# A change to a kernel

A Trainium2 kernel in Tile for eight cores. Each change is traced through the code before it is run; then its result is given, and at the end why.

## The inputs

From the reference program:

~~~python
kernel_name = 'mk_conv_seq_d2_conv_nchw512_r2_19dfc5'
~~~

The reference program's inputs, by name, type and shape, before any split over the cores:

~~~text
x: bfloat16 [16, 256, 32, 32]
L0_conv_gn_w: bfloat16 [256]
L0_conv_gn_b: bfloat16 [256]
L0_conv_qkv_w: bfloat16 [768, 256]
L0_conv_qkv_b: bfloat16 [768]
L0_conv_proj_w: bfloat16 [256, 256]
L0_conv_proj_b: bfloat16 [256]
L1_conv_router_w: bfloat16 [8, 256]
L1_conv_router_b: bfloat16 [8]
L1_conv_w1: bfloat16 [8, 64, 256, 1, 1]
L1_conv_w2: bfloat16 [8, 64, 64, 3, 3]
L1_conv_w3: bfloat16 [8, 256, 64, 1, 1]
L1_conv_g1: bfloat16 [64]
L1_conv_b1: bfloat16 [64]
L1_conv_m1: bfloat16 [64]
L1_conv_v1: bfloat16 [64]
L1_conv_g2: bfloat16 [64]
L1_conv_b2: bfloat16 [64]
L1_conv_m2: bfloat16 [64]
L1_conv_v2: bfloat16 [64]
L1_conv_g3: bfloat16 [256]
L1_conv_b3: bfloat16 [256]
L1_conv_m3: bfloat16 [256]
L1_conv_v3: bfloat16 [256]
~~~

## The kernel

This version passes the check below.

~~~python
import numpy as np
from concourse import mybir, bass
from concourse.libnrt import (PhysicalAddress, get_dma_mask_from_physical,
                              logical_to_physical_core_id)
DT = mybir.dt.bfloat16
F32 = mybir.dt.float32
ALU = mybir.AluOpType
ACT = mybir.ActivationFunctionType
ET = mybir.EngineType
def input_shard_spec():
    return {"x": (("core_a", "core_b", "hbm"), None, None, None)}
def phys_of(logical, node):
    return PhysicalAddress.from_phys(
        logical_to_physical_core_id(logical, node, trn_type="TRN2"), node_id=node)
class Kern:
    def __init__(self, tc, ins, outs):
        self.tc, self.nc, self.ins, self.out = tc, tc.nc, ins, outs[0]
    def evac(self, eng, out, in_, bias=None, relu=False, accum=None):
        nc = self.nc
        if eng == "a":
            func = ACT.Relu if relu else (ACT.Identity if bias is not None else ACT.Copy)
            kw = {}
            if bias is not None:
                kw["bias"] = bias
            if accum is not None:
                kw["accum_out"] = accum
            nc.scalar.activation(out, in_, func, **kw)
        else:
            if bias is None:
                nc.vector.tensor_copy(out, in_)
            elif relu:
                nc.vector.tensor_scalar(out, in_, bias, 0.0, ALU.add, ALU.max)
            elif accum is not None:
                nc.vector.tensor_scalar(out, in_, bias, None, ALU.add, ALU.add, accum_out=accum)
            else:
                nc.vector.tensor_scalar(out, in_, bias, None, ALU.add)
    def setup(self):
        nc, ins, cp, wp = self.nc, self.ins, self.const, self.work
        x = ins["x"]
        self.x = [cp.tile([128, 2, 1024], DT, name=f"x{i}") for i in range(2)]
        xq = [nc.sync, nc.scalar]
        for t in range(2):
            xq[t].dma_start(out=self.x[0][:, t], in_=x[0, t * 128:(t + 1) * 128].rearrange("p h w -> p (h w)"))
        eye = nc.inline_tensor(np.eye(128, dtype=np.float32), name="c_eye")
        d64 = (np.arange(128)[:, None] % 64 == np.arange(128)[None, :] % 64).astype(np.float32)
        bd = (np.arange(128)[:, None] // 8 == np.arange(128)[None, :] // 8).astype(np.float32) / 8.0
        d64t = nc.inline_tensor(d64, name="c_d64")
        bdt = nc.inline_tensor(bd, name="c_bd")
        self.ident = cp.tile([128, 128], DT, name="ident")
        self.d64 = cp.tile([128, 128], DT, name="d64")
        self.bd = cp.tile([128, 128], F32, name="bd")
        va = cp.tile([16, 128], DT, name="va")
        vb = cp.tile([64, 128], DT, name="vb")
        qw = cp.tile([128, 6, 256], DT, name="qw")
        warm = cp.tile([128, 512], DT, name="warm")
        nc.vector.memset(warm[:], 0.0)
        nc.gpsimd.dma_start(self.ident[:], eye[:])
        nc.sync.dma_start(out=qw[:], in_=ins["L0_conv_qkv_w"].rearrange("(k p) c -> p k c", p=128))
        nc.sync.dma_start(out=self.bd[:], in_=bdt[:])
        nc.sync.dma_start(out=va[0:2], in_=ins["L0_conv_gn_w"].rearrange("(k c) -> k c", c=128))
        nc.sync.dma_start(out=va[2:4], in_=ins["L0_conv_gn_b"].rearrange("(k c) -> k c", c=128))
        nc.sync.dma_start(out=va[4:10], in_=ins["L0_conv_qkv_b"].rearrange("(k c) -> k c", c=128))
        nc.sync.dma_start(out=va[10:12], in_=ins["L0_conv_proj_b"].rearrange("(k c) -> k c", c=128))
        nc.sync.dma_start(out=self.x[1][:], in_=x[1].rearrange("(t p) h w -> p t (h w)", p=128))
        nc.gpsimd.dma_start(self.d64[:], d64t[:])
        self.pw = pw = cp.tile([128, 2, 256], DT, name="pw")
        nc.sync.dma_start(out=pw[:], in_=ins["L0_conv_proj_w"].rearrange("(k p) c -> p k c", p=128))
        r = 0
        for n in ("g3", "b3", "m3", "v3"):
            nc.sync.dma_start(out=vb[r:r + 2], in_=ins["L1_conv_" + n].rearrange("(k c) -> k c", c=128))
            r += 2
        for n in ("g1", "b1", "m1", "v1", "g2", "b2", "m2", "v2"):
            for h in range(2):
                nc.sync.dma_start(out=vb[r:r + 1, h * 64:(h + 1) * 64], in_=ins["L1_conv_" + n].rearrange("(k c) -> k c", k=1))
            r += 1
        for t in range(2):
            nc.sync.dma_start(out=vb[r:r + 8], in_=ins["L1_conv_router_w"][:, t * 128:(t + 1) * 128])
            r += 8
        nvb = r
        rb = cp.tile([1, 8], DT, name="rb")
        nc.sync.dma_start(out=rb[:], in_=ins["L1_conv_router_b"].rearrange("(k c) -> k c", k=1))
        w1r = cp.tile([128, 4, 256], DT, name="w1r")
        w2r = cp.tile([128, 4, 576], DT, name="w2r")
        w3r = cp.tile([128, 8, 2, 64], DT, name="w3r")
        for t in range(2):
            nc.sync.dma_start(out=w3r[:, :, t], in_=ins["L1_conv_w3"][:, t * 128:(t + 1) * 128].rearrange("e p i a b -> p e (i a b)"))
        nc.sync.dma_start(out=w1r[:], in_=ins["L1_conv_w1"].rearrange("(k e) o i a b -> (e o) k (i a b)", e=2))
        nc.sync.dma_start(out=w2r[:], in_=ins["L1_conv_w2"].rearrange("(k e) o i a b -> (e o) k (i a b)", e=2))
        self.onesf = cp.tile([128, 128], F32, name="onesf")
        nc.gpsimd.memset(self.onesf[:], 1.0)
        self.onesb = cp.tile([128, 1], DT, name="onesb")
        nc.gpsimd.memset(self.onesb[:], 1.0)
        self.mhalf = cp.tile([128, 8], F32, name="mhalf")
        nc.gpsimd.memset(self.mhalf[:], -0.5)
        self.v = {i: wp.tile([128, 8, 4, 65], DT, name="v", bufs=2) for i in range(2)}
        for i in range(2):
            nc.gpsimd.memset(self.v[i][:, :, :, 64:65], 1.0)
        def warmup(n, rhs):
            ps = self.psM.tile([128, 512], F32, name="M", tag="M")
            for _ in range(n):
                nc.tensor.matmul(ps[:], warm[:, 0:128], rhs, start=True, stop=True)
        warmup(11, warm[:])
        x0 = self.x[0]
        mv = self.mv[0]
        junk = wp.tile([128, 1024], DT, name="junk")
        nc.scalar.activation(junk[:], x0[:, 1], ACT.Copy, scale=1.0 / 1024, accum_out=mv[:, 1, 0:1])
        nc.scalar.activation(junk[:], x0[:, 1], ACT.Square, scale=1.0 / 32, accum_out=mv[:, 1, 1:2])
        self.gn_stats(0, (0,))
        wT_ps = [self.psS.tile([128, 1024], DT, name="S", tag="S") for _ in range(2)]
        self.wT = [cp.tile([128, 768], DT, name=f"wT{t}") for t in range(2)]
        for t in range(2):
            for k in range(6):
                nc.tensor.transpose(wT_ps[t][:, k * 128:(k + 1) * 128], qw[:, k, t * 128:(t + 1) * 128], self.ident[:])
            if t == 0:
                g = self.gn_groups(0)
        self.evac("a", self.wT[0][:], wT_ps[0][:, 0:768])
        va_ps = self.psM.tile([128, 16], DT, name="M", tag="M")
        nc.tensor.transpose(va_ps[:, 0:12], va[0:12], self.ident[0:12, 0:12])
        warmup(6, warm[:])
        rstd = self.gn_rstd(g)
        self.vA = cp.tile([128, 12], F32, name="vA")
        self.evac("v", self.vA[:], va_ps[:, 0:12])
        self.evac("a", self.wT[1][:], wT_ps[1][:, 0:768])
        self.gn_apply(0, g, rstd)
        self.late = (pw, vb, nvb, rb, w1r, w2r, w3r)
    def late_small(self):
        nc, cp = self.nc, self.const
        pw, vb, nvb, rb, w1r, w2r, w3r = self.late
        vps = self.psM.tile([128, 64], DT, name="M", tag="M")
        nc.tensor.transpose(vps[:, 0:nvb], vb[0:nvb], self.ident[0:nvb, 0:nvb])
        vB = cp.tile([128, 64], F32, name="vB")
        self.evac("v", vB[:, 0:nvb], vps[:, 0:nvb])
        self.rwT = vB[:, 16:32].rearrange("p (k e) -> p k e", k=2)
        self.rwb = cp.tile([128, 2, 8], DT, name="rwb")
        nc.gpsimd.tensor_copy(self.rwb[:], self.rwT)
        gv = cp.tile([128, 4, 4], F32, name="gv")
        for i in range(4):
            nc.gpsimd.tensor_copy(gv[:, i, 0:2], vB[:, 2 * i:2 * i + 2])
            nc.gpsimd.tensor_copy(gv[:, i, 2:3], vB[:, 8 + i:9 + i])
            nc.gpsimd.tensor_copy(gv[:, i, 3:4], vB[:, 12 + i:13 + i])
        sc = cp.tile([128, 4], F32, name="bnsc")
        self.bnt = cp.tile([128, 4], F32, name="bnt")
        nc.gpsimd.tensor_scalar(sc[:], gv[:, 3], 1.0, 1e-5, ALU.mult, ALU.add)
        nc.gpsimd.tensor_tensor(sc[:], sc[:], self.mhalf[:, 0:4], ALU.pow)
        nc.gpsimd.tensor_mul(sc[:], sc[:], gv[:, 0])
        nc.gpsimd.tensor_mul(self.bnt[:], sc[:], gv[:, 2])
        nc.gpsimd.tensor_sub(self.bnt[:], gv[:, 1], self.bnt[:])
        w3s = cp.tile([128, 2, 8, 64], DT, name="w3s")
        self.w3s = w3s
        for t in range(2):
            nc.gpsimd.tensor_scalar(w3s[:, t], w3r[:, :, t], sc[:, t:t + 1], 1.0, ALU.mult, ALU.mult)
        self.w1 = cp.tile([128, 4, 256], DT, name="w1")
        self.w2 = cp.tile([128, 4, 9, 64], DT, name="w2")
        nc.gpsimd.tensor_scalar(self.w1[:], w1r[:], sc[:, 2:3], 1.0, ALU.mult, ALU.mult)
        for k in range(4):
            nc.gpsimd.tensor_scalar(self.w2[:, k], w2r[:, k].rearrange("p (i t) -> p t i", t=9), sc[:, 3:4], 1.0,
                                    ALU.mult, ALU.mult)
        self.h1 = [cp.tile([128, 34 * 34 + 8], DT, name=f"h1_{i}") for i in range(2)]
        for i in range(2):
            nc.gpsimd.memset(self.h1[i][:], 0.0)
    def late_pT(self):
        nc, cp, pw = self.nc, self.const, self.pw
        pps = self.psM.tile([128, 2, 256], DT, name="M", tag="M")
        self.pT = cp.tile([128, 2, 256], DT, name="pT")
        for t in range(2):
            for k in range(2):
                nc.tensor.transpose(pps[:, t, k * 128:(k + 1) * 128], pw[:, k, t * 128:(t + 1) * 128], self.ident[:])
        self.evac("v", self.pT[:], pps[:])
    def late_router(self):
        nc, cp = self.nc, self.const
        rb = self.late[3]
        ps = self.psM.tile([128, 2, 8], F32, name="M", tag="M")
        for ct in range(2):
            for k in range(2):
                nc.tensor.matmul(ps[:, ct], self.pw[:, k, ct * 128:(ct + 1) * 128], self.rwb[:, k], start=(k == 0), stop=(k == 1))
        self.MT = cp.tile([128, 2, 8], F32, name="MT")
        nc.vector.tensor_scalar(self.MT[:], ps[:], 1.0 / 1024, None, ALU.mult)
        self.B0 = cp.tile([128, 8], F32, name="B0")
        nc.gpsimd.memset(self.B0[:], 0.0)
        nc.gpsimd.tensor_copy(self.B0[0:1], rb[:])
        vb1k = cp.tile([128, 2], F32, name="vb1k")
        nc.gpsimd.tensor_scalar(vb1k[:], self.vA[:, 8:10], 1024.0, 0.0, ALU.mult, ALU.add)
        for hp in range(2):
            nc.vector.scalar_tensor_tensor(self.B0[:], self.MT[:, hp], vb1k[:, hp:hp + 1], self.B0[:], ALU.mult, ALU.add)
    def base(self, img):
        nc, wp = self.nc, self.work
        mp = wp.tile([128, 2], F32, name="mp", bufs=2)
        nc.vector.tensor_tensor(mp[:], self.mv[img][:, :, 0], self.vA[:, 10:12], ALU.add)
        b = self.B0
        for k in range(2):
            self.bases[img] = wp.tile([128, 8], F32, name=f"base{k}", bufs=2)
            nc.vector.scalar_tensor_tensor(self.bases[img][:], self.rwT[:, k], mp[:, k:k + 1], b[:], ALU.mult, ALU.add)
            b = self.bases[img]
        self.pr[img] = b
    def late_w3T(self, ks):
        nc = self.nc
        for k in ks:
            ps = self.psM.tile([128, 2, 128], DT, name="M", tag="M")
            for t in range(2):
                nc.tensor.transpose(ps[:, t], self.w3s[:, t, 2 * k:2 * k + 2], self.ident[:])
            self.evac("v", self.w3T[:, k].rearrange("p (t o) -> p t o", t=2), ps[:])
    def gn_stats(self, img, ts, cs=(0, 1)):
        nc, wp, x, mv = self.nc, self.work, self.x[img], self.mv[img]
        for t in ts:
            if 0 in cs:
                self.st = wp.tile([128, 2, 6], F32, name="gnst", bufs=2)
            st = self.st
            for c in cs:
                nc.vector.bn_stats(st[:, c], x[:, t, c * 512:(c + 1) * 512])
            if 1 not in cs:
                continue
            ma = wp.tile([128, 2], F32, name="gnma", bufs=2)
            nc.vector.bn_aggr(ma[:], st[:])
            nc.vector.scalar_tensor_tensor(mv[:, t, 1:2], ma[:, 0:1], ma[:, 0:1], ma[:, 1:2], ALU.mult, ALU.add)
            nc.vector.tensor_copy(mv[:, t, 0:1], ma[:, 0:1])
    def gn_groups(self, img):
        gps = self.psM.tile([128, 2, 2], F32, name="M", tag="M")
        self.nc.tensor.matmul(gps[:], self.bd[:], self.mv[img][:], start=True, stop=True)
        return gps
    def gn_rstd(self, gps):
        nc, wp = self.nc, self.work
        g = wp.tile([128, 2, 2], F32, name="gng", bufs=2)
        nc.vector.tensor_copy(g[:], gps[:])
        m2 = wp.tile([128, 2], F32, name="gnm2", bufs=2)
        var = wp.tile([128, 2], F32, name="gnvar", bufs=2)
        nc.vector.tensor_tensor(m2[:], g[:, :, 0], g[:, :, 0], ALU.mult)
        nc.vector.scalar_tensor_tensor(var[:], g[:, :, 1], 1e-5, m2[:], ALU.add, ALU.subtract)
        nc.vector.tensor_scalar(var[:], var[:], 1e-5, None, ALU.max)
        nc.gpsimd.tensor_tensor(var[:], var[:], self.mhalf[:, 0:2], ALU.pow)
        return g, var
    def gn_apply(self, img, gps, rstd):
        nc, wp, x = self.nc, self.work, self.x[img]
        g, var = rstd
        scl = wp.tile([128, 2], F32, name="gnscl", bufs=2)
        sh = wp.tile([128, 2], F32, name="gnsh", bufs=2)
        nc.vector.tensor_mul(scl[:], var[:], self.vA[:, 0:2])
        nc.vector.scalar_tensor_tensor(sh[:], g[:, :, 0], -1.0, scl[:], ALU.mult, ALU.mult)
        nc.vector.tensor_add(sh[:], sh[:], self.vA[:, 2:4])
        self.xn[img] = xn = wp.tile([128, 2, 1024], DT, name="xn", bufs=2)
        for mh in range(2):
            for t in range(2):
                c = slice(mh * 512, mh * 512 + 512)
                nc.vector.tensor_scalar(xn[:, t, c], x[:, t, c], scl[:, t:t + 1], sh[:, t:t + 1], ALU.mult, ALU.add)
    def gn1(self):
        g = self.gn_groups(1)
        self.gn_apply(1, g, self.gn_rstd(g))
    def qk(self, img, oc, mh, eng="v"):
        nc, xn = self.nc, self.xn[img]
        dst = (self.q if oc < 2 else self.k)[img]
        ps = self.psM.tile([128, 512], F32, name="M", tag="M")
        for t in range(2):
            nc.tensor.matmul(ps[:], self.wT[t][:, oc * 128:(oc + 1) * 128], xn[:, t, mh * 512:(mh + 1) * 512],
                             start=(t == 0), stop=(t == 1))
        self.evac(eng, dst[:, oc % 2, mh * 512:(mh + 1) * 512], ps[:], bias=self.vA[:, 4 + oc:5 + oc])
    def vproj(self, img, j):
        nc, xn, v = self.nc, self.xn[img], self.v[img]
        ps = self.psM.tile([128, 2, 256], F32, name="M", tag="M")
        for i in range(2):
            for t in range(2):
                nc.tensor.matmul(ps[:, i], xn[:, t, (j + i) * 128:(j + i + 1) * 128], self.wT[t][:, 512:768],
                                 start=(t == 0), stop=(t == 1))
        self.evac("v", v[:, j:j + 2, :, 0:64], ps[:].rearrange("p j (h d) -> p j h d", h=4))
    def attn_S(self, img, hp, mh, j):
        nc = self.nc
        S = self.psS.tile([128, 2, 512], F32, name="S", tag="S")
        q, k = self.q[img], self.k[img]
        for h in range(2):
            r = slice(h * 64, h * 64 + 64)
            nc.tensor.matmul(S[:, h], k[r, hp, j * 128:(j + 1) * 128], q[r, hp, mh * 512:(mh + 1) * 512],
                             start=True, stop=True)
        P = self.pP.tile([128, 2, 512], DT, name="P")
        nc.scalar.activation(P[:], S[:], ACT.Exp, scale=0.125)
        return P
    def attn_AV(self, img, hp, mh, j, P):
        nc = self.nc
        if j == 0:
            self.av = self.psA.tile([128, 2, 512], F32, name="A", tag="A")
        v = self.v[img]
        for h in range(2):
            for mt in range(4):
                nc.tensor.matmul(self.av[:, h, mt * 65:mt * 65 + 65], P[:, h, mt * 128:(mt + 1) * 128],
                                 v[:, j, hp * 2 + h], start=(j == 0 and mt == 0), stop=(j == 7 and mt == 3))
    def attn_norm(self, img, hp, mh):
        nc, wp = self.nc, self.work
        rec = self.rec[img][:, mh * 2 + hp]
        av = self.av[:, :, 0:260].rearrange("p h (m d) -> p h m d", d=65)
        nc.vector.reciprocal(rec, av[:, :, :, 64:65])
        on = wp.tile([128, 4, 2, 64], DT, name="on", bufs=2)
        for h in range(2):
            nc.vector.tensor_tensor(on[:, :, h], av[:, h, :, 0:64], rec[:, h].to_broadcast([128, 4, 64]), ALU.mult)
        return on
    def attn_tr(self, img, hp, mh, on, eng="v"):
        nc, wp = self.nc, self.work
        ps = self.psM.tile([128, 512], F32, name="M", tag="M")
        cs, tp = ps[:, 511:512], ps[:, 0:256].bitcast(DT)
        for mt in range(4):
            nc.tensor.matmul(cs, on[:, mt], self.onesb[:], start=(mt == 0), stop=(mt == 3))
        for mt in range(4):
            nc.tensor.transpose(tp[:, mt * 128:(mt + 1) * 128], on[:, mt], self.ident[:])
        pr = wp.tile([128, 8], F32, name=f"pr{img}", bufs=4)
        nc.vector.scalar_tensor_tensor(pr[:], self.MT[:, hp], cs, self.pr[img][:], ALU.mult, ALU.add)
        self.pr[img] = pr
        self.evac(eng, self.oT[img][:, hp, mh * 512:(mh + 1) * 512], tp, bias=self.vA[:, 8 + hp:9 + hp])
    def flag(self, img):
        nc, wp = self.nc, self.work
        rec = self.rec[img][:].rearrange("p u h m o -> p (u h m o)")
        low = wp.tile([128, 32], F32, name="glow")
        cnt = wp.tile([128, 1], F32, name="gcnt")
        good = wp.tile([128, 32], F32, name="ggood")
        nc.vector.tensor_scalar(low[:], rec, 1e25, None, ALU.is_le)
        nc.vector.scalar_tensor_tensor(good[:], rec, 1e-25, low[:], ALU.is_ge, ALU.mult, accum_out=cnt[:])
        ps = self.psM.tile([1, 1], F32, name="M", tag="M")
        nc.tensor.matmul(ps[:], cnt[:], self.onesf[:, 0:1], start=True, stop=True)
        n = wp.tile([1, 1], mybir.dt.int32, name="gn_ok", bufs=2)
        nc.vector.tensor_copy(n[:], ps[:])
        self.count[img] = n
    def guard_rows(self, img, hp, mh, h, mt, on):
        nc, wp = self.nc, self.work
        q, k, v = self.q[img], self.k[img], self.v[img]
        r = slice(h * 64, h * 64 + 64)
        m = slice(mh * 512 + mt * 128, mh * 512 + mt * 128 + 128)
        mx = wp.tile([128, 3], F32, name="gmx")
        S = [self.psM.tile([128, 512], F32, name="M", tag="M") for _ in range(2)]
        for c in range(2):
            nc.tensor.matmul(S[c][:], q[r, hp, m], k[r, hp, c * 512:(c + 1) * 512], start=True, stop=True)
            nc.vector.tensor_reduce(mx[:, c:c + 1], S[c][:], mybir.AxisListType.X, ALU.max)
        nc.vector.tensor_tensor(mx[:, 2:3], mx[:, 0:1], mx[:, 1:2], ALU.max)
        nc.vector.tensor_scalar(mx[:, 2:3], mx[:, 2:3], -0.125, None, ALU.mult)
        P = wp.tile([128, 8, 128], DT, name="gP")
        for c in range(2):
            nc.scalar.activation(P[:, 4 * c:4 * c + 4], S[c][:].rearrange("p (j n) -> p j n", j=4), ACT.Exp,
                                 scale=0.125, bias=mx[:, 2:3])
        tp = self.psM.tile([128, 8, 128], DT, name="M", tag="M")
        for j in range(8):
            nc.tensor.transpose(tp[:, j], P[:, j], self.ident[:])
        PT = wp.tile([128, 8, 128], DT, name="gPT")
        nc.vector.tensor_copy(PT[:], tp[:])
        av = self.psM.tile([128, 65], F32, name="M", tag="M")
        for j in range(8):
            nc.tensor.matmul(av[:], PT[:, j], v[:, j, hp * 2 + h], start=(j == 0), stop=(j == 7))
        rec = wp.tile([128, 1], F32, name="grec")
        nc.vector.reciprocal(rec[:], av[:, 64:65])
        nc.vector.tensor_scalar(on[:, mt, h], av[:, 0:64], rec[:], None, ALU.mult)
    def guard(self, img):
        tc, wp = self.tc, self.work
        n = self.nc.values_load(self.count[img][0:1, 0:1], min_val=0, max_val=4096)
        with tc.If(n < 4096, preferred_fallthrough_block=False):
            self.pr[img] = self.bases[img]
            for mh in range(2):
                for hp in range(2):
                    on = wp.tile([128, 4, 2, 64], DT, name="gon")
                    for h in range(2):
                        for mt in range(4):
                            self.guard_rows(img, hp, mh, h, mt, on)
                    self.attn_tr(img, hp, mh, on)
                for oc in range(2):
                    self.proj(img, mh, oc)
            for _ in self.conv(img):
                pass
    def proj(self, img, mh, oc):
        nc = self.nc
        oT, x, x1 = self.oT[img], self.x[img], self.x1[img]
        ps = self.psM.tile([128, 512], F32, name="M", tag="M")
        cols = slice(mh * 512, mh * 512 + 512)
        for t in range(2):
            nc.tensor.matmul(ps[:], self.pT[:, t, oc * 128:(oc + 1) * 128], oT[:, t, cols], start=(t == 0), stop=(t == 1))
        nc.vector.scalar_tensor_tensor(x1[:, oc, cols], ps[:], self.vA[:, 10 + oc:11 + oc], x[:, oc, cols], ALU.add, ALU.add)
    def router(self, img):
        nc, wp = self.nc, self.work
        lg = self.psM.tile([128, 4], F32, name="M", tag="M")
        pr = self.pr[img][:].rearrange("p (k e) -> p e k", e=2)
        for h in range(2):
            nc.tensor.matmul(lg[h * 64:h * 64 + 64], self.onesf[:, 0:64], pr[:, h], start=True, stop=True)
        rs = wp.tile([128, 4], F32, name="rs")
        nc.scalar.activation(rs[:], lg[:], ACT.Tanh, scale=0.5)
        nc.vector.tensor_scalar(rs[:], rs[:], 0.5, 0.5, ALU.mult, ALU.add)
        self.R = wp.tile([128, 4, 128], DT, name="R")
        for k in range(4):
            nc.vector.tensor_scalar(self.R[:, k], self.d64[:], rs[:, k:k + 1], None, ALU.mult)
    def mix1(self, eng="v"):
        nc = self.nc
        self.W1 = self.work.tile([128, 2, 128], DT, name="W1")
        ps = self.psM.tile([128, 2, 128], F32, name="M", tag="M")
        for t in range(2):
            for k in range(4):
                nc.tensor.matmul(ps[:, t], self.w1[:, k, t * 128:(t + 1) * 128], self.R[:, k], start=(k == 0), stop=(k == 3))
        self.evac(eng, self.W1[:], ps[:])
    def mix2(self):
        nc = self.nc
        self.W2 = self.work.tile([128, 6, 64], DT, name="W2")
        ps = self.psM.tile([128, 3, 64], F32, name="M", tag="M")
        for kh in range(3):
            for k in range(4):
                nc.tensor.matmul(ps[:, kh], self.w2[:, k, 3 * kh:3 * kh + 2], self.R[:, k, 0:64], start=(k == 0), stop=(k == 3))
        self.evac("v", self.W2[:, 0:3], ps[:])
        yield
        ps = self.psM.tile([64, 3, 64], F32, name="M", tag="M")
        for kh in range(3):
            for k in range(4):
                nc.tensor.matmul(ps[:, kh], self.w2[:, k, 3 * kh + 2], self.R[:, k, 0:64], start=(k == 0), stop=(k == 3))
        self.evac("v", self.W2[0:64, 3:6], ps[:])
        yield
    def mix3(self, eng="v"):
        nc = self.nc
        self.W3 = self.work.tile([128, 256], DT, name="W3")
        ps = self.psM.tile([128, 256], F32, name="M", tag="M")
        for k in range(4):
            nc.tensor.matmul(ps[:], self.R[:, k], self.w3T[:, k], start=(k == 0), stop=(k == 3))
        self.evac(eng, self.W3[:], ps[:])
    def conv1(self, img, mh, tail):
        nc, x1 = self.nc, self.x1[img]
        h1v = self.h1v[img]
        ps = self.psM.tile([128, 512], F32, name="M", tag="M")
        for t in range(2):
            nc.tensor.matmul(ps[:], self.W1[:, t], x1[:, t, mh * 512:(mh + 1) * 512], start=(t == 0), stop=(t == 1))
        psv = ps[:].rearrange("p (r c) -> p r c", c=32)
        r0 = 1 + mh * 16
        self.evac("v", h1v[0:64, r0:r0 + 16, 1:33], psv[0:64], bias=self.bnt[0:64, 2:3], relu=True)
        self.evac("a" if tail else "v", h1v[64:128, r0:r0 + 16, 0:32], psv[64:128], bias=self.bnt[64:128, 2:3], relu=True)
    def conv2(self, img, tail):
        nc = self.nc
        h1v = self.h1v[img]
        ps = self.psM.tile([128, 512], F32, name="M", tag="M")
        for i in range(6):
            kh = i % 3
            for c in range(2):
                r0 = kh + 16 * c
                if i < 3:
                    lhsT, rhs = self.W2[:, kh], h1v[:, r0:r0 + 16, 0:32]
                else:
                    lhsT, rhs = self.W2[0:64, 3 + kh], h1v[0:64, r0:r0 + 16, 2:34]
                nc.tensor.matmul(ps[c * 64:c * 64 + 64], lhsT, rhs, start=(i == 0), stop=(i == 5))
            if i in (1, 3):
                yield
        self.h2 = h2 = self.work.tile([128, 512], DT, name="h2")
        if tail:
            for eng, c in (("a", slice(0, 256)), ("v", slice(256, 512))):
                self.evac(eng, h2[:, c], ps[:, c], bias=self.bnt[:, 3:4], relu=True)
        else:
            self.evac("v", h2[:], ps[:], bias=self.bnt[:, 3:4], relu=True)
        yield
    def conv3(self, img, oc):
        nc, x1, y = self.nc, self.x1[img], self.y[img]
        pss = [self.psM.tile([128, 512], F32, name="M", tag="M") for _ in range(2)]
        for c in range(2):
            r = slice(c * 64, c * 64 + 64)
            nc.tensor.matmul(pss[c][:], self.W3[r, oc * 128:(oc + 1) * 128], self.h2[r], start=True, stop=True)
        for c in range(2):
            cols = slice(c * 512, c * 512 + 512)
            nc.vector.scalar_tensor_tensor(y[:, oc, cols], pss[c][:], self.bnt[:, oc:oc + 1], x1[:, oc, cols], ALU.add, ALU.add)
        nc.vector.tensor_scalar(y[:, oc], y[:, oc], 0.0, None, ALU.max)
    def conv(self, img):
        self.h1v[img] = self.h1[img][:, 0:34 * 34].rearrange("p (r c) -> p r c", c=34)
        self.router(img)
        yield
        self.mix1()
        yield
        yield from self.mix2()
        self.mix3()
        yield
        for mh in range(2):
            self.conv1(img, mh, False)
            yield
        yield from self.conv2(img, False)
        for oc in range(2):
            self.conv3(img, oc)
            yield
    def tail(self):
        nc, wp, img = self.nc, self.work, 1
        self.h1v[img] = self.h1[img][:, 0:34 * 34].rearrange("p (r c) -> p r c", c=34)
        x, x1, y, oT = self.x[img], self.x1[img], self.y[img], self.oT[img]
        cols = slice(512, 1024)
        pp = self.psS.tile([128, 2, 512], F32, name="S", tag="S")
        for oc in range(2):
            nc.tensor.matmul(pp[:, oc], self.ident[:], x[:, oc, cols], start=True, stop=False)
            nc.tensor.matmul(pp[:, oc], self.pT[:, 0, oc * 128:(oc + 1) * 128], oT[:, 0, cols], start=False, stop=False)
        on = self.ons.pop()
        self.attn_tr(img, 1, 1, on, "a")
        self.router(img)
        for oc in range(2):
            nc.tensor.matmul(pp[:, oc], self.pT[:, 1, oc * 128:(oc + 1) * 128], oT[:, 1, cols], start=False, stop=True)
            self.evac("av"[oc], x1[:, oc, cols], pp[:, oc], bias=self.vA[:, 10 + oc:11 + oc])
        self.mix1("v")
        self.conv1(img, 0, True)
        for _ in self.mix2():
            pass
        self.conv1(img, 1, True)
        self.mix3("a")
        pss = [self.psS.tile([128, 2, 512], F32, name="S", tag="S") for _ in range(2)]
        for oc in range(2):
            for c in range(2):
                nc.tensor.matmul(pss[oc][:, c], self.ident[:], x1[:, oc, c * 512:(c + 1) * 512], start=True, stop=False)
        for _ in self.conv2(img, True):
            pass
        self.flag(img)
        for oc in range(2):
            for c in range(2):
                r = slice(c * 64, c * 64 + 64)
                nc.tensor.matmul(pss[oc][:, c], self.W3[r, oc * 128:(oc + 1) * 128], self.h2[r], start=False, stop=True)
            for c in range(2):
                self.evac("av"[c], y[:, oc, c * 512:(c + 1) * 512], pss[oc][:, c], bias=self.bnt[:, oc:oc + 1], relu=True)
    ORDER = ((0, 0), (0, 1), (1, 0), (1, 1), (4, 0), (2, 0), (5, 0), (3, 0), (4, 1), (6, 0), (5, 1), (7, 0), (2, 1), (3, 1),
             (6, 1), (7, 1))
    def send(self, cc, img):
        nc, tc, out = self.nc, self.tc, self.out
        y, ev = self.y[img], self.every[img]
        for arm in tc.SwitchCoreId([ET.Pool, ET.SP]):
            me = arm.logical % 8
            base = arm.logical - me
            pa = [phys_of(base + s, arm.node_id_4) for s in range(8)]
            sem = lambda s, oc: cc.sems[1 + img * 14 + (s - 1) * 2 + oc]
            if me:
                mask = get_dma_mask_from_physical(arm.pa.phys, pa[0].phys)
                for oc in range(2):
                    cc.remote_dma(ev[oc][:, me - 1], y[:, oc], remote_sem=sem(me, oc), pid=pa[0].pnc,
                                  routing_id=pa[0].rid, dma_engine_mask=mask)
            else:
                for s, oc in self.ORDER:
                    src = y[:, oc]
                    if s:
                        n = bin(get_dma_mask_from_physical(pa[s].phys, pa[0].phys)).count("1")
                        src = ev[oc][:, s - 1]
                        cc.wait_inc(sem(s, oc), n, acquire=[src])
                    nc.sync.dma_start(out=out[2 * s + img, oc * 128:oc * 128 + 128].rearrange("p h w -> p (h w)"), in_=src)
    def run(self):
        tc, nc = self.tc, self.nc
        self.xn, self.q, self.k, self.h1v, self.pr, self.bases, self.count = {}, {}, {}, {}, {}, {}, {}
        with (tc.sbuf_pool(name="const", bufs=1) as self.const,
              tc.sbuf_pool(name="work", bufs=1) as self.work,
              tc.sbuf_pool(name="pp", bufs=8) as self.pP,
              tc.psum_pool(name="psS", bufs=2) as self.psS,
              tc.psum_pool(name="psA", bufs=1) as self.psA,
              tc.psum_pool(name="psM", bufs=2) as self.psM):
            cp = self.const
            mk = lambda n, shape, dt=DT: [cp.tile(shape, dt, name=f"{n}{i}") for i in range(2)]
            self.oT, self.x1, self.y = mk("oT", [128, 2, 1024]), mk("x1_", [128, 2, 1024]), mk("y", [128, 2, 1024])
            self.q, self.k = mk("q", [128, 2, 1024]), mk("k", [128, 2, 1024])
            self.mv, self.rec = mk("mv", [128, 2, 2], F32), mk("rec", [128, 4, 2, 4, 1], F32)
            self.w3T = cp.tile([128, 4, 256], DT, name="w3T")
            self.every = [[cp.tile([128, 7, 1024], DT, name=f"ev{i}{o}") for o in range(2)] for i in range(2)]
            evs = [e[:] for pair in self.every for e in pair]
            with tc.manual_schedule(engines={ET.PE, ET.DVE, ET.Activation}):
                self.setup()
                self.qk(0, 0, 0, "v")
                self.qk(0, 2, 0, "a")
            with tc.collective(replica_groups=[list(range(8))], shared_outs=evs, sems=29) as cc:
                passed = cc.remote_sem_update_broadcast(cc.sems[0]).ins
                with tc.manual_schedule(engines={ET.PE, ET.DVE}):
                    self.attend(cc)
                    self.tail()
                self.guard(1)
                self.send(cc, 1)
                cc.wait_inc(cc.sems[0], passed.remote_sem_inc(), acquire=evs)
    def attend(self, cc):
        steps = [(i, hp, mh, j) for i in range(2) for mh in range(2) for hp in range(2) for j in range(8)]
        ons = self.ons = []
        cv = self.conv(0)
        nxt = lambda: next(cv, None)
        qk, vp = self.qk, self.vproj
        def tr(img, hp, mh):
            self.attn_tr(img, hp, mh, ons.pop(0))
        def fin0():
            self.guard(0)
            self.send(cc, 0)
        st = self.gn_stats
        fill = {
            0: [(qk, 0, 2, 1), (vp, 0, 0)],
            1: [(vp, 0, 2), (vp, 0, 4), (self.late_small,)],
            2: [(vp, 0, 6), (qk, 0, 1, 0)],
            3: [(qk, 0, 3, 0), (self.late_pT,)],
            4: [(qk, 0, 3, 1), (self.late_router,)],
            5: [(qk, 0, 0, 1), (self.base, 0), (st, 1, (0,), (0,))],
            6: [(tr, 0, 0, 0), (st, 1, (0,), (1,))],
            7: [(qk, 0, 1, 1), (st, 1, (1,), (0,))],
            8: [(self.late_w3T, (0, 1)), (st, 1, (1,), (1,))],
            9: [(self.late_w3T, (2, 3)), (self.base, 1)],
            10: [(tr, 0, 1, 0), (self.gn1,)],
            11: [(self.proj, 0, 0, 0)],
            12: [(self.proj, 0, 0, 1)],
            13: [(qk, 1, 0, 0)],
            14: [(tr, 0, 0, 1), (qk, 1, 2, 0)],
            15: [(qk, 1, 2, 1)],
            16: [(vp, 1, 0), (vp, 1, 2)],
            17: [(vp, 1, 4), (vp, 1, 6)],
            18: [(tr, 0, 1, 1), (qk, 1, 1, 0)],
            19: [(self.proj, 0, 1, 0), (qk, 1, 3, 0), (nxt,)],
            20: [(self.proj, 0, 1, 1), (nxt,)],
            21: [(qk, 1, 3, 1), (nxt,)],
            22: [(tr, 1, 0, 0), (nxt,)],
            23: [(qk, 1, 0, 1), (nxt,)],
            24: [(nxt,), (nxt,)],
            25: [(nxt,), (self.flag, 0)],
            26: [(tr, 1, 1, 0), (nxt,)],
            27: [(qk, 1, 1, 1), (nxt,)],
            28: [(nxt,), (nxt,)],
            29: [(fin0,), (self.proj, 1, 0, 0)],
            30: [(tr, 1, 0, 1), (self.proj, 1, 0, 1)],
        }
        pend = []
        def do_av():
            s, P = pend.pop(0)
            self.attn_AV(*s, P)
            if s[3] == 7:
                ons.append(self.attn_norm(*s[:3]))
        for p in range(32):
            n = 2 * p
            pend.append((steps[n], self.attn_S(*steps[n])))
            if p == 0:
                pend.append((steps[1], self.attn_S(*steps[1])))
            for _ in range(2 if p > 1 else 0):
                do_av()
            for f, *a in fill.get(p, ()):
                f(*a)
            if p:
                pend.append((steps[n + 1], self.attn_S(*steps[n + 1])))
        while pend:
            do_av()
def kernel(tc, ins, outs):
    Kern(tc, ins, outs).run()
~~~

## The check

Each version is built for the chip and then run in the instruction-level simulator with its race detector on. The run must end, and the outputs must be finite and agree with the reference within bounds. A version can fail by a data race, a semaphore race, a deadlock, NaN or inf, wrong values, a read of memory that it has not written, or a refusal by the build. The simulator fills memory that was never written with NaN and refuses most reads of bytes that still belong to an earlier tile. Tile gives a tile its slot at its first write; tiles of one tag take their slots in the order in which the code first writes them, while other ready work may be reordered; a deadlock over slots is found when the kernel is built. The race detector takes semaphore waits and drains, with what follows from them, as order. Queue order serves between TensorE's matmuls and transposes, except in the row-tile case below; on another engine it does not order a compute instruction's write after an earlier compute instruction's read, whatever the distance. It also counts as data races, when nothing orders them, two engines on one PSUM bank and 32-partition quadrant, reads included; two matmuls from different row tiles of one tiling mode into one bank and quadrant; and two Pool instructions in which different Q7 cores both read or both write the same 16 partitions, the cores being counted from each operand's start partition. A wait on an engine's compute instruction covers its earlier compute instructions. Most reads of SBUF or PSUM bytes last written under another tensor's name are refused, padding included.

## Change 1, to the kernel above

~~~diff
--- before.py
+++ after.py
@@ -52,7 +52,7 @@
         va = cp.tile([16, 128], DT, name="va")
         vb = cp.tile([64, 128], DT, name="vb")
         qw = cp.tile([128, 6, 256], DT, name="qw")
-        warm = cp.tile([128, 512], DT, name="warm")
+        self.warm = warm = cp.tile([128, 512], DT, name="warm")
         nc.vector.memset(warm[:], 0.0)
         nc.gpsimd.dma_start(self.ident[:], eye[:])
         nc.sync.dma_start(out=qw[:], in_=ins["L0_conv_qkv_w"].rearrange("(k p) c -> p k c", p=128))
@@ -191,7 +191,6 @@
             self.bases[img] = wp.tile([128, 8], F32, name=f"base{k}", bufs=2)
             nc.vector.scalar_tensor_tensor(self.bases[img][:], self.rwT[:, k], mp[:, k:k + 1], b[:], ALU.mult, ALU.add)
             b = self.bases[img]
-        self.pr[img] = b
     def late_w3T(self, ks):
         nc = self.nc
         for k in ks:
@@ -297,9 +296,8 @@
             nc.tensor.matmul(cs, on[:, mt], self.onesb[:], start=(mt == 0), stop=(mt == 3))
         for mt in range(4):
             nc.tensor.transpose(tp[:, mt * 128:(mt + 1) * 128], on[:, mt], self.ident[:])
-        pr = wp.tile([128, 8], F32, name=f"pr{img}", bufs=4)
-        nc.vector.scalar_tensor_tensor(pr[:], self.MT[:, hp], cs, self.pr[img][:], ALU.mult, ALU.add)
-        self.pr[img] = pr
+        so_far = self.pr if hp or mh else self.bases
+        nc.vector.scalar_tensor_tensor(self.pr[img][:], self.MT[:, hp], cs, so_far[img][:], ALU.mult, ALU.add)
         self.evac(eng, self.oT[img][:, hp, mh * 512:(mh + 1) * 512], tp, bias=self.vA[:, 8 + hp:9 + hp])
     def flag(self, img):
         nc, wp = self.nc, self.work
@@ -314,15 +312,15 @@
         n = wp.tile([1, 1], mybir.dt.int32, name="gn_ok", bufs=2)
         nc.vector.tensor_copy(n[:], ps[:])
         self.count[img] = n
-    def guard_rows(self, img, hp, mh, h, mt, on):
+    def guard_rows(self, img, mt, hp, h, on):
         nc, wp = self.nc, self.work
         q, k, v = self.q[img], self.k[img], self.v[img]
         r = slice(h * 64, h * 64 + 64)
-        m = slice(mh * 512 + mt * 128, mh * 512 + mt * 128 + 128)
+        nc.vector.tensor_copy(self.qz[r, h], q[r, hp, bass.ds(mt * 128, 128)])
         mx = wp.tile([128, 3], F32, name="gmx")
         S = [self.psM.tile([128, 512], F32, name="M", tag="M") for _ in range(2)]
         for c in range(2):
-            nc.tensor.matmul(S[c][:], q[r, hp, m], k[r, hp, c * 512:(c + 1) * 512], start=True, stop=True)
+            nc.tensor.matmul(S[c][:], self.qz[:, h], k[:, hp, c * 512:(c + 1) * 512], start=True, stop=True)
             nc.vector.tensor_reduce(mx[:, c:c + 1], S[c][:], mybir.AxisListType.X, ALU.max)
         nc.vector.tensor_tensor(mx[:, 2:3], mx[:, 0:1], mx[:, 1:2], ALU.max)
         nc.vector.tensor_scalar(mx[:, 2:3], mx[:, 2:3], -0.125, None, ALU.mult)
@@ -340,23 +338,27 @@
             nc.tensor.matmul(av[:], PT[:, j], v[:, j, hp * 2 + h], start=(j == 0), stop=(j == 7))
         rec = wp.tile([128, 1], F32, name="grec")
         nc.vector.reciprocal(rec[:], av[:, 64:65])
-        nc.vector.tensor_scalar(on[:, mt, h], av[:, 0:64], rec[:], None, ALU.mult)
-    def guard(self, img):
+        nc.vector.tensor_scalar(on[:, hp, bass.ds(mt, 1), h].rearrange("p a d -> p (a d)"), av[:, 0:64], rec[:], None, ALU.mult)
+    def guard(self, img, projs, conv):
         tc, wp = self.tc, self.work
         n = self.nc.values_load(self.count[img][0:1, 0:1], min_val=0, max_val=4096)
         with tc.If(n < 4096, preferred_fallthrough_block=False):
-            self.pr[img] = self.bases[img]
+            on = wp.tile([128, 2, 8, 2, 64], DT, name="gon")
+            self.qz = wp.tile([128, 2, 128], DT, name="gqz")
+            self.nc.vector.memset(self.qz[:], 0.0)
+            with tc.For_i(0, 8) as mt:
+                for hp in range(2):
+                    for h in range(2):
+                        self.guard_rows(img, mt, hp, h, on)
             for mh in range(2):
                 for hp in range(2):
-                    on = wp.tile([128, 4, 2, 64], DT, name="gon")
-                    for h in range(2):
-                        for mt in range(4):
-                            self.guard_rows(img, hp, mh, h, mt, on)
-                    self.attn_tr(img, hp, mh, on)
-                for oc in range(2):
-                    self.proj(img, mh, oc)
-            for _ in self.conv(img):
-                pass
+                    self.attn_tr(img, hp, mh, on[:, hp, 4 * mh:4 * mh + 4])
+                if mh in projs:
+                    for oc in range(2):
+                        self.proj(img, mh, oc)
+            if conv:
+                for _ in self.conv(img):
+                    pass
     def proj(self, img, mh, oc):
         nc = self.nc
         oT, x, x1 = self.oT[img], self.x[img], self.x1[img]
@@ -470,23 +472,32 @@
         self.h1v[img] = self.h1[img][:, 0:34 * 34].rearrange("p (r c) -> p r c", c=34)
         x, x1, y, oT = self.x[img], self.x1[img], self.y[img], self.oT[img]
         cols = slice(512, 1024)
-        pp = self.psS.tile([128, 2, 512], F32, name="S", tag="S")
+        bank = lambda: self.psS.tile([128, 2, 512], F32, name="S", tag="S")
+        pp = bank()
+        idle = bank()
+        def spin(n):
+            for _ in range(n):
+                nc.tensor.matmul(idle[:, 0], self.warm[:, 0:128], self.warm[:], start=True, stop=True)
         for oc in range(2):
             nc.tensor.matmul(pp[:, oc], self.ident[:], x[:, oc, cols], start=True, stop=False)
             nc.tensor.matmul(pp[:, oc], self.pT[:, 0, oc * 128:(oc + 1) * 128], oT[:, 0, cols], start=False, stop=False)
-        on = self.ons.pop()
-        self.attn_tr(img, 1, 1, on, "a")
+        spin(3)
+        self.attn_tr(img, 1, 1, self.ons.pop(), "a")
+        spin(1)
         self.router(img)
         for oc in range(2):
             nc.tensor.matmul(pp[:, oc], self.pT[:, 1, oc * 128:(oc + 1) * 128], oT[:, 1, cols], start=False, stop=True)
-            self.evac("av"[oc], x1[:, oc, cols], pp[:, oc], bias=self.vA[:, 10 + oc:11 + oc])
+        for oc in range(2):
+            self.evac("a", x1[:, oc, cols], pp[:, oc], bias=self.vA[:, 10 + oc:11 + oc])
+        spin(3)
         self.mix1("v")
+        m2 = self.mix2()
+        next(m2)
         self.conv1(img, 0, True)
-        for _ in self.mix2():
-            pass
+        next(m2)
         self.conv1(img, 1, True)
         self.mix3("a")
-        pss = [self.psS.tile([128, 2, 512], F32, name="S", tag="S") for _ in range(2)]
+        pss = [bank(), bank()]
         for oc in range(2):
             for c in range(2):
                 nc.tensor.matmul(pss[oc][:, c], self.ident[:], x1[:, oc, c * 512:(c + 1) * 512], start=True, stop=False)
@@ -524,7 +535,7 @@
                     nc.sync.dma_start(out=out[2 * s + img, oc * 128:oc * 128 + 128].rearrange("p h w -> p (h w)"), in_=src)
     def run(self):
         tc, nc = self.tc, self.nc
-        self.xn, self.q, self.k, self.h1v, self.pr, self.bases, self.count = {}, {}, {}, {}, {}, {}, {}
+        self.xn, self.q, self.k, self.h1v, self.bases, self.count = {}, {}, {}, {}, {}, {}
         with (tc.sbuf_pool(name="const", bufs=1) as self.const,
               tc.sbuf_pool(name="work", bufs=1) as self.work,
               tc.sbuf_pool(name="pp", bufs=8) as self.pP,
@@ -536,6 +547,7 @@
             self.oT, self.x1, self.y = mk("oT", [128, 2, 1024]), mk("x1_", [128, 2, 1024]), mk("y", [128, 2, 1024])
             self.q, self.k = mk("q", [128, 2, 1024]), mk("k", [128, 2, 1024])
             self.mv, self.rec = mk("mv", [128, 2, 2], F32), mk("rec", [128, 4, 2, 4, 1], F32)
+            self.pr = mk("pr", [128, 8], F32)
             self.w3T = cp.tile([128, 4, 256], DT, name="w3T")
             self.every = [[cp.tile([128, 7, 1024], DT, name=f"ev{i}{o}") for o in range(2)] for i in range(2)]
             evs = [e[:] for pair in self.every for e in pair]
@@ -548,7 +560,7 @@
                 with tc.manual_schedule(engines={ET.PE, ET.DVE}):
                     self.attend(cc)
                     self.tail()
-                self.guard(1)
+                self.guard(1, (0, 1), True)
                 self.send(cc, 1)
                 cc.wait_inc(cc.sems[0], passed.remote_sem_inc(), acquire=evs)
     def attend(self, cc):
@@ -559,8 +571,7 @@
         qk, vp = self.qk, self.vproj
         def tr(img, hp, mh):
             self.attn_tr(img, hp, mh, ons.pop(0))
-        def fin0():
-            self.guard(0)
+        def send0():
             self.send(cc, 0)
         st = self.gn_stats
         fill = {
@@ -582,18 +593,18 @@
             15: [(qk, 1, 2, 1)],
             16: [(vp, 1, 0), (vp, 1, 2)],
             17: [(vp, 1, 4), (vp, 1, 6)],
-            18: [(tr, 0, 1, 1), (qk, 1, 1, 0)],
-            19: [(self.proj, 0, 1, 0), (qk, 1, 3, 0), (nxt,)],
-            20: [(self.proj, 0, 1, 1), (nxt,)],
-            21: [(qk, 1, 3, 1), (nxt,)],
+            18: [(tr, 0, 1, 1), (self.flag, 0), (qk, 1, 1, 0)],
+            19: [(qk, 1, 3, 0), (self.guard, 0, (0,), False), (nxt,)],
+            20: [(self.proj, 0, 1, 0), (self.proj, 0, 1, 1)],
+            21: [(nxt,), (qk, 1, 3, 1), (nxt,)],
             22: [(tr, 1, 0, 0), (nxt,)],
             23: [(qk, 1, 0, 1), (nxt,)],
             24: [(nxt,), (nxt,)],
-            25: [(nxt,), (self.flag, 0)],
+            25: [(nxt,), (nxt,)],
             26: [(tr, 1, 1, 0), (nxt,)],
-            27: [(qk, 1, 1, 1), (nxt,)],
-            28: [(nxt,), (nxt,)],
-            29: [(fin0,), (self.proj, 1, 0, 0)],
+            27: [(nxt,), (qk, 1, 1, 1)],
+            28: [(nxt,), (send0,)],
+            29: [(self.proj, 1, 0, 0)],
             30: [(tr, 1, 0, 1), (self.proj, 1, 0, 1)],
         }
         pend = []
~~~

### Trace

1. Hunks in order.
 - `self.warm` names the existing warm tile.
 - `base` no longer sets `self.pr[img]`.
 - `attn_tr` writes one persistent `self.pr[img]`, reading `bases` for (hp, mh) = (0, 0) and `pr` otherwise.
 - `guard_rows` takes a loop index `mt` and stages q through a zero-padded `self.qz` [128,2,128]. It writes `on[:, hp, ds(mt,1), h]`.
 - `guard` gets `projs` and `conv`, one `gon` [128,2,8,2,64] and `tc.For_i(0, 8)`.
 - `tail` adds `idle` from tag S, `spin`, both x1 evacuations on ACT, and `mix2` interleaved with `conv1`.
 - `run` makes `pr` constant tiles and drops one dict.
 - `attend` moves `flag(0)` to p=18, `guard(0)` to p=19, and the projections, `nxt` calls and `send0` around them.

2. Is `self.pr` defined before use, and is the sum right? The init line has six names (`xn, q, k, h1v, bases, count`) and six dicts. `mk("pr", ...)` runs before `setup`. The first `tr` for image 0 is p=6 with (0,0), and `(self.base, 0)` is p=5. That call reads `self.bases[0]` and writes `pr[0]` whole. Then p=10 (1,0), p=14 (0,1) and p=18 (1,1) each read `pr[0]` and rewrite it in place, element for element. Image 1 runs `base` at 9, then 22, 26, 30 and the tail, (0,0) first. Nothing reads `pr` before it is written.

3. Can `bases` lose its slot? Name `base1`, bufs=2, has one tile per image, so `bases[0]` and `bases[1]` both stay for the guards. `base0` is read only by the next instruction.

4. Is `rec[0]` complete when `flag(0)` runs at p=18? From p=2, `do_av` handles steps 2(p-2) and 2(p-2)+1. At p=17 that is 30 and 31; step 31 is (0, hp 1, mh 1, j 7), so `attn_norm` writes the last slice of `rec[0]` there. At p=18 `tr` pops that entry, then `flag` reads all 32 columns. The data is there, with an M tile that is evacuated at once.

5. Does `conv(0)` still see its data in order? Its yields are router 1, mix1 2, mix2 3 and 4, mix3 5, conv1 6 and 7, conv2 8, 9 and 10, conv3 11 and 12. The `nxt` calls are p=19: 1; 21: 2, 3; 22: 4; 23: 5; 24: 6, 7; 25: 8, 9; 26: 10; 27: 11; 28: 12, then `send0`. The second conv3 half is traced before `send0`, so `y[0]` is complete. Router (1) follows the guard at p=19 and reads the final `pr[0]`. The mh=1 projections at p=20 precede conv1 at p=24.

6. Does an M slot run short around conv2? Its `ps` is first written at p=25 and held past call 9. At p=26 `tr` takes the other slot, and DVE reads it in the two instructions after its matmuls. Call 10 finishes `ps` and evacuates it. Call 11 at p=27 then takes both slots for `pss`, with both earlier tiles readable to their release, and `qk` comes after this first half of conv3. `flag`, which stood at p=25, is gone from there. No cycle.

7. What is live across the guard at p=19? Steps 34 and 35 (image 1, j=2, 3) have just run, so `self.av` is an open accumulation in psA's two banks, unlike at the old p=29. Inside the guard, matmuls write only tag M tiles: S, tp, av and the `attn_tr` and `proj` tiles. M banks are separate from psA, and `first_mm`, by the Trainium skill's PSUM page, clears only the bank it writes. The open groups keep their bits.

8. Guard body, if taken. First trip mt=0, hp=0, h=0: `qz` was memset on all 128 partitions, then `qz[0:64, 0]` gets q columns 0–127. `matmul(S[c], qz[:, h], k[:, hp, ...])` contracts 128 rows, and rows 64–127 are zero against finite k, giving the same scores. With h=1, `qz[64:128, 1]` is filled and rows 0–63 stay zero. A middle trip, mt=3, reads columns 384–511; the last, mt=7, reads 896–1023 of 1024. The result goes to `on[:, hp, mt, h]`, [128,1,64] merged to [128,64]. Afterwards `on[:, hp, 4*mh:4*mh+4]` is [128,4,2,64], the shape `attn_tr` took before, and all eight mt and both heads are filled. The dynamic offsets sit only on VectorE operands, in the free dimension.

9. Slots within the body: two S tiles, then tp waits for one to be released after its Exp, which needs only `mx`, written by VectorE before. Then av. Needing two slots at most, this ends. `qz` rewritten for the next hp must follow the PE read; Tile tracks that dependency, and the back edge is a full barrier.

10. Is the loop legal inside an If under `manual_schedule`? The language describes `For_i` as a basic loop with tiles in its body; the printed call omits the step, and its default is not printed. The builder's treatment of this nesting is not in the printed lines, so nothing is concluded against it. At run time, count is 128·32 = 4096 for ordinary denominators, so the branch is skipped and the loop never runs.

11. With `projs=(0,)` the skipped or taken guard leaves mh=1 projection to p=20, which reads the repaired `oT`. Guard 1 passes `(0, 1), True`, covering all.

12. Tail, S slots: `pp` is written first, `idle` at `spin(3)`, both slots filled. `pss[0]` and `pss[1]` come after the last `spin` and the x1 evacuations; ACT reads of `pp` release one slot, the last spin releases the other. All spins precede `pss` in PE order. Could the spin collide with a reader? `idle[:, 0]` is never read by another engine, and its matmuls use all 128 rows, so no row tiles differ. `warm` is zeroed in setup under the same name.

13. x1 evacuation: both `pp` halves are one bank each (512 fp32 = 2 KiB); ACT takes both with bias, Identity. PE finishes each group before ACT takes its half. Legal, and conv1 mh=1 and the identity matmuls wait on ACT through the tile.

14. `mix2` is advanced by two `next` calls; the second runs through the `W2[0:64, 3:6]` evacuation to its final `yield`, so no write is missing before conv2. M tiles alternate between mix2 and conv1, each evacuated at once.

15. Space: gon grows from 1024 to 4096 B, gqz adds 512 B, and eight pr buffers become two. Roughly 142 KB constants, 33 KB work and 16 KB P leave well over 15 KB of about 208 KiB.

16. Weighing: no race, slot cycle or missing write was found. The riskiest new access is `pr[0]`, read by `router(0)` right after a conditional block; `so_far[img][:]` into the persistent tile closes it, since both paths leave the same tile written. The residual risk is a build refusal for the loop nested in the If. The forecast is a pass.

Verdict before the run: it passes the check (chance of passing: 79 in 100).

### Result

The version passed the check.

## Why change 1 passed

A near version read memory that it had not written, or went out of bounds:

~~~text
concourse.bass_interp.WorkerFailure: Worker process crashed during simulation: 1 (exit code 1), 2 (exit code 1), 3 (exit code 1), 4 (exit code 1), 5 (exit code 1), 6 (exit code 1), 7 (exit code 1), 8 (exit code 1)
Worker 1 raised RuntimeError: Attempt to read data for sbuf tensor pr0_1294 (id: 158) accessed memory that's potentially conflicting with
- pr0_868 (line 300, id: 120)
(The other
~~~

From that version to this one:

~~~diff
--- before.py
+++ after.py
@@ -192,5 +192,4 @@
             nc.vector.scalar_tensor_tensor(self.bases[img][:], self.rwT[:, k], mp[:, k:k + 1], b[:], ALU.mult, ALU.add)
             b = self.bases[img]
-        self.pr[img] = b
     def late_w3T(self, ks):
         nc = self.nc
@@ -298,7 +297,6 @@
         for mt in range(4):
             nc.tensor.transpose(tp[:, mt * 128:(mt + 1) * 128], on[:, mt], self.ident[:])
-        pr = wp.tile([128, 8], F32, name=f"pr{img}", bufs=4)
-        nc.vector.scalar_tensor_tensor(pr[:], self.MT[:, hp], cs, self.pr[img][:], ALU.mult, ALU.add)
-        self.pr[img] = pr
+        so_far = self.pr if hp or mh else self.bases
+        nc.vector.scalar_tensor_tensor(self.pr[img][:], self.MT[:, hp], cs, so_far[img][:], ALU.mult, ALU.add)
         self.evac(eng, self.oT[img][:, hp, mh * 512:(mh + 1) * 512], tp, bias=self.vA[:, 8 + hp:9 + hp])
     def flag(self, img):
@@ -353,5 +351,4 @@
                     for h in range(2):
                         self.guard_rows(img, mt, hp, h, on)
-            self.pr[img] = self.bases[img]
             for mh in range(2):
                 for hp in range(2):
@@ -539,5 +536,5 @@
     def run(self):
         tc, nc = self.tc, self.nc
-        self.xn, self.q, self.k, self.h1v, self.pr, self.bases, self.count = {}, {}, {}, {}, {}, {}, {}
+        self.xn, self.q, self.k, self.h1v, self.bases, self.count = {}, {}, {}, {}, {}, {}
         with (tc.sbuf_pool(name="const", bufs=1) as self.const,
               tc.sbuf_pool(name="work", bufs=1) as self.work,
@@ -551,4 +548,5 @@
             self.q, self.k = mk("q", [128, 2, 1024]), mk("k", [128, 2, 1024])
             self.mv, self.rec = mk("mv", [128, 2, 2], F32), mk("rec", [128, 4, 2, 4, 1], F32)
+            self.pr = mk("pr", [128, 8], F32)
             self.w3T = cp.tile([128, 4, 256], DT, name="w3T")
             self.every = [[cp.tile([128, 7, 1024], DT, name=f"ev{i}{o}") for o in range(2)] for i in range(2)]
@@ -605,6 +603,6 @@
             25: [(nxt,), (nxt,)],
             26: [(tr, 1, 1, 0), (nxt,)],
-            27: [(nxt,), (nxt,)],
-            28: [(send0,), (qk, 1, 1, 1)],
+            27: [(nxt,), (qk, 1, 1, 1)],
+            28: [(nxt,), (send0,)],
             29: [(self.proj, 1, 0, 0)],
             30: [(tr, 1, 0, 1), (self.proj, 1, 0, 1)],
~~~

The easiest place to break was the router's partial sum across the guard, now traced at p=19, before `router(0)` reads it. In the near version, `attn_tr` made a new tile each call, `pr = wp.tile([128, 8], F32, name=f"pr{img}", bufs=4)`, and rebound `self.pr[img] = pr` in Python. Tracing the guard's If body therefore left `self.pr[0]` bound to a tile that only the taken branch writes.

For image 0 there are four `tr` calls in the main line and four in the guard. With four buffers the guard's tiles reuse the slots of the first four. When the branch is skipped, those bytes still carry an earlier tile's name, so the later read in `router` is refused. The message fits: `pr0_1294` read over `pr0_868`. The message does not name the instruction, but only `attn_tr` and `router` read these tiles, and after a skipped branch only `router(0)` reads the guard's last one.

Here `self.pr = mk("pr", [128, 8], F32)` gives each image one constant tile, and `nc.vector.scalar_tensor_tensor(self.pr[img][:], ...)` updates it in place. Branch taken or not, the name and bytes are the same, and `so_far = self.pr if hp or mh else self.bases` restarts the sum from `bases` in the guard. The deciding rule, that most reads of bytes last written under another tensor's name are refused, comes from the check and the message. The taken branch is not shown to have run.

On a chip. No chip run of this version is shown, and a pass in the simulator leaves that open.

The trace in hindsight. The forecast was right. Step 2 followed the in-place sum, and step 16 named `pr[0]` after the conditional block with the `so_far` line that closes it; that is the near version's fault. Recounts hold: twelve yields in `conv(0)` against twelve `nxt` calls, `rec[0]` complete at p=17, and at most two M slots held. Step 10 rested on unprinted code for `For_i` inside an If; the pass settles that the build accepts it, while the loop body itself is not shown to have run. Step 15's space sum was a rough estimate; the build settles it.

To carry over. When a tile is rebound in Python inside a runtime If and read after it, check that the skipped branch leaves the tile read later written under that same name; a persistent tile updated in place on both paths does.
